# Causal masking of the gated cross-attention: mask moved from the decay exponent to the query-key products, with their PSUM evacuation moved from ScalarE to VectorE

A Trainium2 kernel in raw Bass, reviewed for correctness before it was run.

## The reference

~~~python
import numpy as np
import jax
import jax.numpy as jnp
def _softmax(x, axis=-1):
    return jax.nn.softmax(x, axis=axis)
def _gelu(x):
    return jax.nn.gelu(x, approximate=True)
def _silu(x):
    return jax.nn.silu(x)
def _sigmoid(x):
    return jax.nn.sigmoid(x)
def _layernorm(x, axis=-1, eps=1e-05):
    m = jnp.mean(x, axis=axis, keepdims=True)
    v = jnp.var(x, axis=axis, keepdims=True)
    return (x - m) / jnp.sqrt(v + eps)
def _scatter_add(tgt, idx, src, axis=0):
    return tgt.at[idx].add(src)
def _segment_sum(src, seg, n):
    return jax.ops.segment_sum(src, seg, n)
kernel_name = 'mk_decoder_preln_d1_seqx_r4_d82642'
def setup_inputs(seed: int=0):
    np.random.seed(seed)
    _w = jnp.asarray
    def _rec_inputs():
        import jax
        import jax.numpy as jnp
        _rk = jax.random.key(seed)
        x = -0.0005207 + 1.001 * jax.random.normal(jax.random.fold_in(_rk, 1), (128, 128, 256), jnp.float32)
        _lenS = 128 - jax.random.randint(jax.random.fold_in(_rk, 7), (128,), 0, max(1, 128 // 4) + 1, jnp.int32)
        _lenS2 = 128 - jax.random.randint(jax.random.fold_in(_rk, 8), (128,), 0, max(1, 128 // 4) + 1, jnp.int32)
        _ctx_1024P = jax.random.normal(jax.random.fold_in(_rk, 11), (128, 16, 256), jnp.float32)
        _ctx_1024c = jax.random.dirichlet(jax.random.fold_in(_rk, 511), 0.3 * jnp.ones((16,), jnp.float32), (128, 128))
        _ctx_1024t = jnp.einsum('bsk,bkd->bsd', _ctx_1024c, _ctx_1024P)
        _ctx_1024t = _ctx_1024t * jax.lax.rsqrt(jnp.mean(jnp.square(_ctx_1024t)) + 1e-12) * 0.953939
        ctx_1024 = -0.000514642 + 1.00011 * (_ctx_1024t + 0.3 * jax.random.normal(jax.random.fold_in(_rk, 611), (128, 128, 256), jnp.float32))
        return (x, ctx_1024)
    x, ctx_1024 = _rec_inputs()
    def _L0_attn_setup():
        import jax, jax.numpy as jnp
        import numpy as np
        SPS_AMPLIFY = 1.5
        SPS_DAMPEN = 0.3
        SPS_DEEP_QUESTION = 0.1
        SPS_EXCLAIM = 0.85
        SPS_QUESTION = 0.25
        SPS_SUPER_EXCLAIM = 0.95
        B, S, D = (4, 512, 256)
        NUM_HEADS = 16
        HEAD_DIM = D // NUM_HEADS
        SCALE = HEAD_DIM ** (-0.5)
        def sps_pro(x):
            xn = jax.nn.sigmoid(x)
            mult = jnp.where(xn > SPS_SUPER_EXCLAIM, 2.0, jnp.where(xn > SPS_EXCLAIM, SPS_AMPLIFY, jnp.where(xn < SPS_DEEP_QUESTION, 0.1, jnp.where(xn < SPS_QUESTION, SPS_DAMPEN, 1.0))))
            return x * mult
        key = jax.random.key(seed)
        k0, k1, k2, k3, k4 = jax.random.split(key, 5)
        s = 1.0 / np.sqrt(D)
        return {'x': jax.random.normal(k0, (B, S, D), dtype=jnp.float32), 'W_qkv': jax.random.uniform(k1, (D, 3 * D), dtype=jnp.float32, minval=-s, maxval=s), 'b_qkv': jax.random.uniform(k2, (3 * D,), dtype=jnp.float32, minval=-s, maxval=s), 'W_proj': jax.random.uniform(k3, (D, D), dtype=jnp.float32, minval=-s, maxval=s), 'b_proj': jax.random.uniform(k4, (D,), dtype=jnp.float32, minval=-s, maxval=s)}
    _L0_attn_all = _L0_attn_setup()
    _L0_attn_in = {k: v for k, v in _L0_attn_all.items() if k in ('W_qkv', 'b_qkv', 'W_proj', 'b_proj')}
    del _L0_attn_all
    def _L0_xattn_setup():
        import jax, jax.numpy as jnp
        import numpy as np
        DIM = 256
        HEADS = 8
        HEAD_DIM = DIM // HEADS
        TAU = HEAD_DIM ** 0.5
        BS, SEQ = (1, 512)
        key = jax.random.key(seed)
        kq, kk, kv, kb = jax.random.split(key, 4)
        q = jax.random.normal(kq, (BS, SEQ, DIM), jnp.float32)
        k = jax.random.normal(kk, (BS, SEQ, DIM), jnp.float32)
        v = jax.random.normal(kv, (BS, SEQ, DIM), jnp.float32)
        Wi_w = jnp.zeros((HEADS, 3 * DIM), jnp.float32)
        Wi_b = 0.1 * jax.random.normal(kb, (HEADS,), jnp.float32)
        Wf_w = jnp.zeros((HEADS, 3 * DIM), jnp.float32)
        Wf_b = jnp.linspace(3.0, 6.0, HEADS, dtype=jnp.float32)
        gn_w = jnp.ones((DIM,), jnp.float32)
        gn_b = jnp.zeros((DIM,), jnp.float32)
        return {'q': q, 'k': k, 'v': v, 'Wi_w': Wi_w, 'Wi_b': Wi_b, 'Wf_w': Wf_w, 'Wf_b': Wf_b, 'gn_w': gn_w, 'gn_b': gn_b}
    _L0_xattn_all = _L0_xattn_setup()
    _L0_xattn_in = {k: v for k, v in _L0_xattn_all.items() if k in ('Wi_w', 'Wi_b', 'Wf_w', 'Wf_b', 'gn_w', 'gn_b')}
    del _L0_xattn_all
    def _L0_ffn_setup():
        import jax, jax.numpy as jnp
        import numpy as np
        LORA_DIM = 16
        LORA_TOKEN_INDEX = 1
        B, S, D, H = (4, 512, 256, 1024)
        key = jax.random.key(seed)
        ks = jax.random.split(key, 6)
        x = jax.random.normal(ks[0], (B, S, D), dtype=jnp.float32)
        W1 = jax.random.normal(ks[1], (H, D), dtype=jnp.float32) * 0.02
        b1 = jnp.zeros((H,), dtype=jnp.float32)
        W2 = jax.random.normal(ks[2], (D, H), dtype=jnp.float32) * 0.02
        b2 = jnp.zeros((D,), dtype=jnp.float32)
        scale = jnp.asarray(0.001, dtype=jnp.float32)
        return {'x': x, 'W1': W1, 'b1': b1, 'W2': W2, 'b2': b2, 'scale': scale}
    _L0_ffn_all = _L0_ffn_setup()
    _L0_ffn_in = {k: v for k, v in _L0_ffn_all.items() if k in ('W1', 'b1', 'W2', 'b2', 'scale')}
    del _L0_ffn_all
    return {'x': x, 'ctx_1024': ctx_1024, 'L0_attn_W_qkv': _L0_attn_in['W_qkv'], 'L0_attn_b_qkv': _L0_attn_in['b_qkv'], 'L0_attn_W_proj': _L0_attn_in['W_proj'], 'L0_attn_b_proj': _L0_attn_in['b_proj'], 'L0_xattn_Wi_w': _L0_xattn_in['Wi_w'], 'L0_xattn_Wi_b': _L0_xattn_in['Wi_b'], 'L0_xattn_Wf_w': _L0_xattn_in['Wf_w'], 'L0_xattn_Wf_b': _L0_xattn_in['Wf_b'], 'L0_xattn_gn_w': _L0_xattn_in['gn_w'], 'L0_xattn_gn_b': _L0_xattn_in['gn_b'], 'L0_ffn_W1': _L0_ffn_in['W1'], 'L0_ffn_b1': _L0_ffn_in['b1'], 'L0_ffn_W2': _L0_ffn_in['W2'], 'L0_ffn_b2': _L0_ffn_in['b2'], 'L0_ffn_scale': _L0_ffn_in['scale']}
def reference(x, ctx_1024, L0_attn_W_qkv, L0_attn_b_qkv, L0_attn_W_proj, L0_attn_b_proj, L0_xattn_Wi_w, L0_xattn_Wi_b, L0_xattn_Wf_w, L0_xattn_Wf_b, L0_xattn_gn_w, L0_xattn_gn_b, L0_ffn_W1, L0_ffn_b1, L0_ffn_W2, L0_ffn_b2, L0_ffn_scale):
    import jax
    import jax.numpy as jnp
    def _L0_attn_ref(x, W_qkv, b_qkv, W_proj, b_proj):
        import jax, jax.numpy as jnp
        import numpy as np
        SPS_AMPLIFY = 1.5
        SPS_DAMPEN = 0.3
        SPS_DEEP_QUESTION = 0.1
        SPS_EXCLAIM = 0.85
        SPS_QUESTION = 0.25
        SPS_SUPER_EXCLAIM = 0.95
        B, S, D = (4, 512, 256)
        NUM_HEADS = 16
        HEAD_DIM = D // NUM_HEADS
        SCALE = HEAD_DIM ** (-0.5)
        def sps_pro(x):
            xn = jax.nn.sigmoid(x)
            mult = jnp.where(xn > SPS_SUPER_EXCLAIM, 2.0, jnp.where(xn > SPS_EXCLAIM, SPS_AMPLIFY, jnp.where(xn < SPS_DEEP_QUESTION, 0.1, jnp.where(xn < SPS_QUESTION, SPS_DAMPEN, 1.0))))
            return x * mult
        qkv = jnp.einsum('bsd,de->bse', x, W_qkv) + b_qkv
        q, k, v = jnp.split(qkv, 3, axis=-1)
        attn = jnp.einsum('bsd,btd->bst', q, k) * SCALE
        attn = sps_pro(attn)
        attn = jax.nn.softmax(attn, axis=-1)
        out = jnp.einsum('bst,btd->bsd', attn, v)
        out = jnp.einsum('bsd,de->bse', out, W_proj) + b_proj
        return out
    def _L0_xattn_ref(q, k, v, Wi_w, Wi_b, Wf_w, Wf_b, gn_w, gn_b):
        import jax, jax.numpy as jnp
        import numpy as np
        DIM = 256
        HEADS = 8
        HEAD_DIM = DIM // HEADS
        TAU = HEAD_DIM ** 0.5
        BS, SEQ = (1, 512)
        bs, seq, dim = q.shape
        gate_in = jnp.concatenate([q, k, v], axis=-1)
        itilde = jnp.einsum('bsd,hd->bhs', gate_in, Wi_w) + Wi_b[None, :, None]
        ftilde = jnp.einsum('bsd,hd->bhs', gate_in, Wf_w) + Wf_b[None, :, None]
        csum = jnp.cumsum(jax.nn.log_sigmoid(ftilde), axis=-1)
        Fmat = csum[..., :, None] - csum[..., None, :]
        mask = jnp.tril(jnp.ones((seq, seq), dtype=bool))
        F_act = jnp.where(mask, Fmat, -jnp.inf)
        Dtilde = F_act + itilde[..., None, :]
        max_d = jnp.max(Dtilde, axis=-1, keepdims=True)
        D = jnp.exp(Dtilde - max_d)
        qh = q.reshape(bs, seq, HEADS, HEAD_DIM).transpose(0, 2, 1, 3)
        kh = k.reshape(bs, seq, HEADS, HEAD_DIM).transpose(0, 2, 1, 3)
        vh = v.reshape(bs, seq, HEADS, HEAD_DIM).transpose(0, 2, 1, 3)
        Ctilde = jnp.einsum('bhid,bhjd->bhij', qh, kh) * D / TAU
        maxit = jnp.maximum(jnp.abs(jnp.sum(Ctilde, axis=-1, keepdims=True)), jnp.exp(-max_d))
        Htilde = jnp.einsum('bhij,bhjd->bhid', Ctilde, vh) / (maxit + 1e-06)
        x = Htilde.transpose(0, 2, 1, 3).reshape(bs * seq, HEADS, HEAD_DIM)
        mean = jnp.mean(x, axis=-1, keepdims=True)
        var = jnp.var(x, axis=-1, keepdims=True)
        xn = (x - mean) / jnp.sqrt(var + 1e-05)
        out = xn.reshape(bs * seq, DIM) * gn_w + gn_b
        return out.reshape(bs, seq, DIM)
    def _L0_ffn_ref(x, W1, b1, W2, b2, scale):
        import jax, jax.numpy as jnp
        import numpy as np
        LORA_DIM = 16
        LORA_TOKEN_INDEX = 1
        B, S, D, H = (4, 512, 256, 1024)
        Bx, Sx, Dx = x.shape
        Hx = W1.shape[0]
        lt = jax.lax.dynamic_slice_in_dim(x, LORA_TOKEN_INDEX, LORA_DIM, axis=1)
        even = lt[:, ::2, :]
        odd = lt[:, 1::2, :]
        m1 = (even[:, :4, :, None] * odd[:, :4, None, :]).reshape(Bx, Hx, Dx)
        m2 = (even[:, 4:, :, None] * odd[:, 4:, None, :]).reshape(Bx, Dx, Hx)
        h = jnp.einsum('bsd,hd->bsh', x, W1) + scale * jnp.einsum('bsd,bhd->bsh', x, m1) + b1
        h = jax.nn.gelu(h, approximate=False)
        out = jnp.einsum('bsh,oh->bso', h, W2) + scale * jnp.einsum('bsh,boh->bso', h, m2) + b2
        return out
    x = x + _L0_attn_ref(_layernorm(x, axis=-1), L0_attn_W_qkv, L0_attn_b_qkv, L0_attn_W_proj, L0_attn_b_proj)
    x = x + _L0_xattn_ref(_layernorm(x, axis=-1), ctx_1024, ctx_1024, L0_xattn_Wi_w, L0_xattn_Wi_b, L0_xattn_Wf_w, L0_xattn_Wf_b, L0_xattn_gn_w, L0_xattn_gn_b)
    x = x + _L0_ffn_ref(_layernorm(x, axis=-1), L0_ffn_W1, L0_ffn_b1, L0_ffn_W2, L0_ffn_b2, L0_ffn_scale)
    return x
_drawn_inputs = setup_inputs
def setup_inputs(seed=0):
    import zlib
    import numpy as np
    out = dict(_drawn_inputs(seed))
    spreads = {'L0_xattn_Wi_w': (0.0, 0.1),
     'L0_xattn_Wf_w': (0.0, 0.1),
     'L0_xattn_gn_w': (1.0, 0.2),
     'L0_xattn_gn_b': (0.0, 0.1),
     'L0_ffn_b1': (0.0, 0.365),
     'L0_ffn_b2': (0.0, 0.1)}
    factors = {'L0_xattn_Wi_b': 64.0}
    for name, (base, spread) in spreads.items():
        noise = np.random.default_rng([zlib.crc32(name.encode()), seed]).standard_normal(out[name].shape)
        drawn = base * np.exp(spread * noise) if base else spread * noise
        out[name] = jnp.asarray(drawn.astype(out[name].dtype))
    for name, factor in factors.items():
        out[name] = (out[name] * factor).astype(out[name].dtype)
    return out
~~~

## The kernel before

This version passed the check below.

Parts that the change does not touch are left out, as marked.

~~~python
from contextlib import ExitStack
import math
import numpy as np
import concourse.bass as bass
from concourse import mybir
F32 = mybir.dt.float32
BF16 = mybir.dt.bfloat16
F32R = mybir.dt.float32r
ACT = mybir.ActivationFunctionType
ALU = mybir.AluOpType
AX_X = mybir.AxisListType.X
P = 128
D = 256
S = 128
G = 4
N = G * S
KD = D // P
HID = 1024
KH = HID // P
HEADS = 8
HD = D // HEADS
R = 4
CB = 4
U = D // CB
EPS = 1e-5
SCALE = (D // 16) ** -0.5
TAU = math.sqrt(HD)
LN_TAU = math.log(TAU)
BIAS_ROW = R
ORDER = (0, 2, 4, 6, 1, 3, 5, 7)
CLAMP = 1e12
BANDS = (-math.log(9.0), -math.log(3.0), math.log(17.0 / 3.0), math.log(19.0))
EXP_SET = "natural_log_exp_and_others"
class Counter:
    def __init__(self, handle, per, base=0):
        self.h, self.per, self.base = handle, per, base
    def at(self, it, k):
        return it * self.per + (self.base + k)
class Chain(Counter):
    def start(self, it):
        self.it, self.k = it, 0
    def link(self, eng, ins):
        self.k += 1
        ins.then_inc(self.h, 1)
        eng.wait_ge(self.h, self.at(self.it, self.k))
    def mark(self, ins):
        self.k += 1
# ... lines 48 to 53 left out
def build(nc, x, ctx_in, W_qkv, b_qkv, W_proj, b_proj, Wi_w, Wi_b, Wf_w, Wf_b, gn_w, gn_b,
          W1, b1, W2, b2, scale, out):
    NG = x.shape[0] // G
    STEPS = NG + 2
    LAST = STEPS - 1
    ctx = ExitStack()
    with ctx:
        def sb(name, shape, dt=F32):
            return ctx.enter_context(nc.sbuf_tensor(name, shape, dt))
        def sem(name):
            return ctx.enter_context(nc.semaphore(name))
        opened = []
        def per_step(name, per, base=None):
            c = Counter(sem(name), per, 1 if base is None else base)
            if base is None:
                opened.append(c)
            return c
# ... lines 71 to 77 left out
        gnw_b = sb("gnw_b", [P, D])
        gnb_b = sb("gnb_b", [P, D])
        sc_b = sb("sc_b", [P, 1])
        b1c = sb("b1c", [P, KH])
        WgT = sb("WgT", [P, 4, 32])
        gbias = sb("gbias", [P, 1])
        W1h = sb("W1h", [P, KD, HID], F32R)
        W1l = sb("W1l", [P, KD, HID], F32R)
        W2f = sb("W2f", [P, KH, D])
        own_t = sb("own_t", [P, 2 * G])
        own_g = sb("own_g", [P, G])
        sel_t = sb("sel_t", [P, 2 * G, R])
        sel_g = sb("sel_g", [P, G, CB * R])
        bias_row = sb("bias_row", [P, 1])
        pick = sb("pick", [96, 32], BF16)
        ident_h = sb("ident_h", [P, P], BF16)
        later = sb("later", [P, P], BF16)
        onehot = sb("onehot", [P, HEADS, 32])
        sel_i = sb("sel_i", [P, 32])
        sel_f = sb("sel_f", [P, 32])
        sel_nf = sb("sel_nf", [P, 32])
        ones = sb("ones", [P, P])
        lntau = sb("lntau", [P, 1])
        xin = sb("xin", [P, G, D])
        xn1 = sb("xn1", [P, G, D])
        xn1T = sb("xn1T", [P, KD, N])
        qT = sb("qT", [P, KD, N])
        rowterm = sb("rowterm", [P, G])
        sc = sb("sc", [P, N])
        band_a = sb("band_a", [P, N])
        band_b = sb("band_b", [P, N])
        y = sb("y", [P, N])
# ... lines 110 to 112 left out
        PT = sb("PT", [P, N])
# ... lines 114 to 116 left out
        xn2T = sb("xn2T", [P, KD, N])
        QKs = sb("QKs", [P, G, HEADS, P])
        ctxn = sb("ctxn", [P, G, D])
        ctxT = sb("ctxT", [P, KD, N])
# ... lines 121 to 133 left out
        emT = sb("emT", [P, 32])
        dx = [qT[:, i, :] for i in range(2)]
        C = sb("C", [P, 2, HEADS, P])
        HS = sb("HS", [P, 2, 3 * P])
        HT = sb("HT", [P, 2, 3 * P])
# ... lines 139 to 151 left out
        Z = sb("Z", [P, KD, R, 32])
        Zo = sb("Zo", [P, KD, 32])
        E = sb("E", [P, P])
        T = sb("T", [P, 2, N])
# ... lines 156 to 167 left out
        def bank(name):
            return ctx.enter_context(nc.psum_tensor(name, [P, 512], F32))
        TAB = [bank("TA"), bank("TB")]
        UAB = [bank("UA"), bank("UB")]
        DD = bank("DD")
        QQ = bank("QQ")
        PV = bank("PV")
        GT = bank("GT")
        UP = UAB + [PV, TAB[1]]
        QKB = [TAB[0], QQ, GT, DD]
        DB = [DD, QQ]
        PB = [PV, UAB[1]]
        OB = [UAB[0], UAB[0], UAB[1], UAB[0]]
        w1n = [xn3T[:, :, :].rearrange("p a b -> p (a b)").rearrange("p (q d) -> p q d", q=4), vc[:, :, :]]
        w2n = [t[:, :, :].rearrange("p a b -> p (a b)") for t in (ctxT, qT)]
        stage = QKs[:, :, :, :].rearrange("p a b c -> p (a b c)")
        wn = stage[:, 0:1536].rearrange("p (k e) -> p k e", k=KD)
        wT = stage[:, 1536:3072].rearrange("p (w k d) -> p w k d", w=3, k=KD)
# ... lines 186 to 264 left out
        zo_ok = per_step("zo_ok", 1)
        c_ok = per_step("c_ok", 2 * G)
        x2_ok = per_step("x2_ok", G)
        hred_ok = per_step("hred_ok", G)
# ... lines 269 to 279 left out
        o_g = out.rearrange("(g b) s d -> g s b d", b=G)
        row = lambda a: a.rearrange("(o n) -> o n", o=1).broadcast_to([P, a.shape[0]])
        block = ctx.enter_context(nc.Block())
        @block.sync
        def _(sp):
            def load(dst, src, signal=s_load):
                sp.dma_start(dst, src, allow_slow_non_contiguous=True).then_inc(signal, 16)
            sp.dma_start(xin[:, :, :], x_g[0]).then_inc(x_loaded.h, 16)
            load(wn, W_qkv.rearrange("(k p) e -> p k e", p=P), s_load_a)
# ... lines 289 to 331 left out
            for it in range(2):
                step(it, min(it + 1, NG - 1), it, 0)
            with sp.Fori(2, NG - 1) as it:
                step(it, it + 1, it, it - 2)
            for it in range(NG - 1, LAST):
                step(it, NG - 1, min(it, NG - 1), it - 2)
            ev_rows(LAST)
            sp.wait_ge(ot_ok.h, ot_ok.at(LAST, G))
            sp.dma_start(o_g[NG - 1], ot[:, :, :]).then_inc(stored.h, 16)
            sp.wait_ge(x_loaded.h, x_loaded.at(LAST, 0))
            sp.wait_ge(e_loaded.h, e_loaded.at(LAST, 0))
            sp.wait_ge(ctx_loaded.h, ctx_loaded.at(LAST, 0))
            sp.wait_ge(stored.h, stored.at(STEPS, 0))
        @block.gpsimd
        def _(pool):
            for c in opened:
                pool.sem_inc(c.h, 1)
            pool.memset(ident[:, :], 0.0).then_inc(s_idz, 1)
            pool.memset(sel_i[:, :], 0.0)
            pool.memset(ident_h[:, :], 0.0)
            pool.memset(later[:, :], 0.0)
            pool.memset(sel_f[:, :], 0.0)
            pool.memset(sel_nf[:, :], 0.0)
            pool.memset(pick[:, :], 0.0)
            pool.memset(onehot[:, :, :], 0.0).then_inc(s_idz, 1)
            pool.wait_ge(s_idz, 2)
            pool.affine_select(out=ident[:, :], in_=ident[:, :], compare_op=ALU.not_equal, fill=1.0,
                               base=0, pattern=[[-1, P]], channel_multiplier=1).then_inc(s_ident, 1)
            for t, base, val in ((sel_i, 0, 1.0), (sel_f, -8, 1.0), (sel_nf, -8, -1.0)):
                v = t[:, :].rearrange("p (b h) -> p b h", b=G)
                pool.affine_select(out=v, in_=v, compare_op=ALU.not_equal, fill=val, base=base,
                                   pattern=[[-32, G], [-1, 8]], channel_multiplier=1)
            pool.affine_select(out=pick[0:32, :], in_=pick[0:32, :], compare_op=ALU.not_equal, fill=1.0,
                               base=0, pattern=[[-1, 32]], channel_multiplier=1)
            pool.affine_select(out=ident_h[:, :], in_=ident_h[:, :], compare_op=ALU.not_equal, fill=1.0,
                               base=0, pattern=[[-1, P]], channel_multiplier=1)
            pool.affine_select(out=later[:, :], in_=later[:, :], compare_op=ALU.is_ge, fill=-1e30,
                               base=0, pattern=[[1, P]], channel_multiplier=-1)
            pool.memset(onehot[:, 0:4, 0:1], 1.0)
            pool.memset(onehot[:, 4:8, 1:2], 1.0)
            pool.memset(ones[:, :], 1.0)
            pool.memset(lntau[:, :], LN_TAU)
            pool.memset(bias_row[:, :], 0.0)
            pool.memset(sel_t[:, :, :], 0.0)
            pool.memset(sel_g[:, :, :], 0.0).then_inc(s_idz, 1)
            pool.wait_ge(s_idz, 3)
            pool.affine_select(out=bias_row[:, :], in_=bias_row[:, :], compare_op=ALU.not_equal, fill=1.0,
                               base=-BIAS_ROW, pattern=[[-1, 1]], channel_multiplier=1)
            v = sel_t[:, :, :].rearrange("p (j b) r -> p j b r", j=2)
            pool.affine_select(out=v, in_=v, compare_op=ALU.not_equal, fill=1.0, base=0,
                               pattern=[[-4, 2], [-8, G], [-32, R]], channel_multiplier=1)
            v = sel_g[:, :, :].rearrange("p b (c r) -> p b c r", c=CB)
            pool.affine_select(out=v, in_=v, compare_op=ALU.not_equal, fill=1.0, base=0,
                               pattern=[[-8, G], [-32, CB], [-1, R]], channel_multiplier=1)
            for t in (WgT, x2, xn2, xn3, x3, Z, Zo, E, Ev, em):
                pool.memset(t[tuple([slice(None)] * len(t.shape))], 0.0)
            pool.memset(gbias[:, :], 0.0).then_inc(s_zero, 1)
            pool.wait_ge(s_set_v, SETUP_V)
            def step(it):
# ... lines 391 to 393 left out
                pool.wait_ge(xn3l_ok.h, xn3l_ok.at(it, 2))
                pool.tensor_tensor(xg[:, :, :], x2[:, :, :], gnb_b[:, :].unsqueeze(1).broadcast_to([P, G, D]),
                                   ALU.add).then_inc(xg_ok.h, 1)
                pool.wait_ge(x_loaded.h, x_loaded.at(it, 0))
                pool.wait_ge(xn_ok[1].h, xn_ok[1].at(it, 0))
                pool.wait_ge(xg_ok.h, xg_ok.at(it, 1))
                pool.tensor_tensor(x2[:, :, :], xin[:, :, :], cvp[:, :].unsqueeze(1).broadcast_to([P, G, D]),
                                   ALU.add).then_inc(xb_ok.h, 1)
                pool.wait_ge(hmean_ok.h, hmean_ok.at(it, 0))
                pool.wait_ge(pv_mm.h, pv_mm.at(it, 0))
                pool.tensor_tensor(vc[:, :, :].rearrange("p b (h d) -> p (b h) d", h=HEADS),
                                   ctxn[:, :, :].rearrange("p b (h d) -> p (b h) d", h=HEADS),
                                   hmean[:, :].unsqueeze(2).broadcast_to([P, G * HEADS, HD]),
                                   ALU.subtract).then_inc(vc_ok.h, 1)
                for b in range(G):
# ... lines 409 to 413 left out
        def _(act):
# ... lines 415 to 425 left out
            def evac(it, mm, ok, banks, dst, free):
                for c in range(KD):
                    act.wait_ge(mm.h, mm.at(it, c + 1))
                    if c == 0:
                        for f in free:
                            act.wait_ge(f.h, f.at(it, f.per))
                    act.activation(dst[:, c, :], banks[c][:, :], ACT.Copy).then_inc(ok.h, 1)
            def evac_xn1T(it):
                evac(it, xn1T_mm, xn1T_ok, TAB, xn1T, [score_mm])
            def evac_xn2T(it):
                for c in range(KD):
                    act.wait_ge(xn2T_mm.h, xn2T_mm.at(it, c + 1))
                    if c == 0:
                        act.wait_ge(gate_mm.h, gate_mm.at(it, 0))
                        act.wait_ge(qk_mm.h, qk_mm.at(it, 0))
                    act.activation(xn2T[:, c, :], DB[1 - c][:, :], ACT.Copy).then_inc(xn2T_ok.h, 1)
            def evac_ctxT(it):
                evac(it, ctxT_mm, ctxT_ok, [QQ, DD], ctxT, [qk_mm])
            def evac_qT(it, m):
                act.wait_ge(qT_mm.h, qT_mm.at(it, m + 1))
                act.wait_ge(score_mm.h, score_mm.at(it, 1))
                act.wait_ge(c_ok.h, c_ok.at(it, 2 * G))
                act.activation(qT[:, m, :], TAB[m][:, :], ACT.Identity, bias=cq[:, m:m + 1]).then_inc(qT_ok.h, 1)
            evac_xn1T(-1)
# ... lines 450 to 452 left out
            def step(it, last=False):
                a.start(it)
                for c in range(KD):
                    act.wait_ge(xn3T_mm.h, xn3T_mm.at(it, c + 1))
                    if c == 0:
                        act.wait_ge(down_mm.h, down_mm.at(it, 0))
                    act.activation(xn3T[:, c, :], (QQ, DD)[c][:, :], ACT.Copy).then_inc(xn3T_ok.h, 1)
                for c in range(KD):
                    act.activation(xn3h[:, c, :], (QQ, DD)[c][:, :], ACT.Copy).then_inc(xn3h_ok.h, 1)
                act.wait_ge(x3_ok.h, x3_ok.at(it, 0))
                act.wait_ge(stored.h, stored.at(it, 0))
                act.activation(ot[:, :, :], x3[:, :, :], ACT.Copy).then_inc(xf_ok.h, 1)
                if not last:
                    act.wait_ge(score_mm.h, score_mm.at(it, 1))
                    act.wait_ge(rowterm_ok.h, rowterm_ok.at(it, 1))
                    for b in range(G):
                        ins = act.activation(sc[:, b * S:(b + 1) * S], TAB[0][:, b * S:(b + 1) * S], ACT.Identity,
                                             bias=rowterm[:, b:b + 1], scale=SCALE)
                    ins.then_inc(sc_ok.h, 1)
                    evac_xn2T(it)
                    act.wait_ge(gate_ok.h, gate_ok.at(it, 1))
                    a.link(act, act.activation(gabs[:, :], gate[:, :], ACT.Abs))
                    a.link(act, act.activation(lsig[:, :], gabs[:, :], ACT.Exp, scale=-1.0))
                    act.activation(gabs[:, :], lsig[:, :], ACT.Ln, bias=1.0).then_inc(lnsig_ok.h, 1)
                act.preload_act_table(ACT.Gelu)
                def keep_qk(t):
                    act.wait_ge(qk_mm.h, qk_mm.at(it, t + 1))
                    if t == 0:
                        act.wait_ge(c_ok.h, c_ok.at(it, 0))
                    for r in range(4):
                        act.activation(QKs[:, 2 * t:2 * t + 2, r::4, :],
                                       QKB[r][:, :].rearrange("p (b f i) -> p b f i", b=2, f=2), ACT.Copy)\
                            .then_inc(QKs_ok.h, 1)
                for i, hc in enumerate(ORDER):
                    if i == 4 and not last:
                        keep_qk(0)
                        keep_qk(1)
                    act.wait_ge(up_mm.h, up_mm.at(it, i + 1))
                    act.activation(hs_all[:, hc, :], UP[i % 4][:, :], ACT.Gelu, bias=b1c[:, hc:hc + 1])\
                        .then_inc(h_ok.h, 1)
                if last:
                    return
                act.preload_act_table_set(EXP_SET)
                def dexp(b, hf):
                    act.wait_ge(d_mm.h, d_mm.at(it, 2 * b + hf + 1))
                    act.wait_ge(c_ok.h, c_ok.at(it, max(2 * b + hf - 1, 0)))
                    act.activation(dx[hf], DB[hf][:, :], ACT.Exp)\
                        .then_inc(dexp_ok.h, 1)
                def hs(b):
                    act.wait_ge(pv_mm.h, pv_mm.at(it, b + 1))
                    act.wait_ge(ht_mm.h, ht_mm.at(it, max(b - 1, 0)))
                    act.activation(HS[:, b % 2, :], PB[b % 2][:, 0:3 * P], ACT.Copy).then_inc(HS_ok.h, 1)
                def ht(b):
                    act.wait_ge(ht_mm.h, ht_mm.at(it, b + 1))
                    if b >= 2:
                        act.wait_ge(ng_ok.h, ng_ok.at(it, b - 1))
                        act.wait_ge(hred_ok.h, hred_ok.at(it, b - 1))
                    act.activation(HT[:, b % 2, :], PB[b % 2][:, 0:3 * P], ACT.Copy).then_inc(HT_ok.h, 1)
                    act.wait_ge(HT_ok.h, HT_ok.at(it, b + 1))
                    act.wait_ge(hred_ok.h, hred_ok.at(it, b))
# ... lines 513 to 519 left out
                def px_copy(m):
                    act.wait_ge(px_mm.h, px_mm.at(it, m + 1))
                    act.activation(pxT[:, m, :], TAB[m][:, :], ACT.Copy).then_inc(px_ok.h, 1)
                def PT_copy():
                    act.wait_ge(PT_mm.h, PT_mm.at(it, 1))
                    act.activation(PT[:, :], TAB[1][:, :], ACT.Copy).then_inc(PT_ok.h, 1)
                act.wait_ge(md_ok.h, md_ok.at(it, 1))
                act.activation(em[0:32, :], em[0:32, :], ACT.Exp, scale=-1.0, bias=lntau[0:32, :]).then_inc(em_ok.h, 1)
# ... lines 528 to 558 left out
            with act.Fori(0, LAST) as it:
                step(it)
            step(LAST, last=True)
        @block.vector
        def _(dve):
# ... lines 564 to 672 left out
            def step(it, last=False):
# ... lines 674 to 677 left out
                for k in range(KD):
                    ins = dve.tensor_scalar(Z[:, k, :, 0:32:4].rearrange("p r (b j) -> p r b j", j=2),
                                            tokens[:, k, :, 2:2 + 2 * R:2].rearrange("p b r -> p r b")
                                            .unsqueeze(3).broadcast_to([P, R, G, 2]),
                                            sc_b[:, 0:1], None, ALU.mult)
                ins.then_inc(z_ok.h, 1)
# ... lines 684 to 686 left out
                for c in range(KD):
                    dve.wait_ge(xn3h_ok.h, xn3h_ok.at(it, c + 1))
                    dve.tensor_tensor(xn3l[:, c, :], xn3T[:, c, :], xn3h[:, c, :].bitcast(F32), ALU.subtract)\
                       .then_inc(xn3l_ok.h, 1)
                if not last:
                    row_terms(it, link)
                dve.wait_ge(gram_mm.h, gram_mm.at(it, 1))
                dve.wait_ge(up_mm.h, up_mm.at(it, 0))
                for j in range(2):
                    dve.tensor_tensor(T[:, j, :].rearrange("p (b s) -> p b s", b=G),
                                      GT[:, :].rearrange("p (b s) -> p b s", b=G),
                                      own_t[:, G * j:G * j + G].unsqueeze(2).broadcast_to([P, G, S]),
                                      ALU.mult).then_inc(t_ok.h, 1)
                if not last:
                    dve.wait_ge(gate_mm.h, gate_mm.at(it, 1))
                    dve.tensor_scalar(gate[:, :], GT[:, 0:P], gbias[:, 0:1], None, ALU.add).then_inc(gate_ok.h, 1)
                if not last:
                    dve.wait_ge(lnsig_ok.h, lnsig_ok.at(it, 1))
                    link(dve.scalar_tensor_tensor(lsig[:, :], gate[:, :], 0.0, gabs[:, :], ALU.min, ALU.subtract))
                    dve.tensor_tensor_scan(csum[:, :], ones[:, :], lsig[:, :], 0.0, ALU.mult, ALU.add)\
                       .then_inc(csum_ok.h, 1)
                if not last:
                    dve.wait_ge(sc_ok.h, sc_ok.at(it, 1))
                    band_lo = v.mark(dve.tensor_scalar(band_a[:, :], sc[:, :], BANDS[0], 0.3, ALU.is_ge, ALU.mult))
                    band_hi = v.mark(dve.tensor_scalar(band_b[:, :], sc[:, :], BANDS[3], None, ALU.is_gt))
                    dve.wait_ge(sel_mm.h, sel_mm.at(it, 1))
                    dve.tensor_copy(acs[:, :], DD[0:32, 0:2 * P]).then_inc(acs_ok.h, 1)
                    dve.wait_ge(v.h, v.upto(band_lo))
                    band_lo = v.mark(dve.scalar_tensor_tensor(band_a[:, :], sc[:, :], BANDS[1], band_a[:, :],
                                                              ALU.is_ge, ALU.max))
                    dve.wait_ge(acs_ok.h, acs_ok.at(it, 1))
                    run_max = v.mark(dve.tensor_tensor_scan(am[:, 1, :], acs[:, 0:P], acs[:, 0:P], -3e38,
                                                            ALU.max, ALU.max))
                    dve.tensor_copy(am[:, 0, :], acs[:, 0:P])
                    dve.wait_ge(v.h, v.upto(band_hi))
                    band_hi = v.mark(dve.scalar_tensor_tensor(band_b[:, :], sc[:, :], BANDS[2], band_b[:, :],
                                                              ALU.is_gt, ALU.add))
                    dve.wait_ge(v.h, v.upto(run_max))
                    dve.wait_ge(em_mm.h, em_mm.at(it, 0))
                    arg = v.mark(dve.tensor_tensor(em[0:32, :], am[:, 1, :], acs[:, P:2 * P], ALU.add))
                    dve.wait_ge(v.h, v.upto(band_hi))
                    band = v.mark(dve.scalar_tensor_tensor(band_a[:, :], band_b[:, :], 0.5, band_a[:, :],
                                                           ALU.mult, ALU.add))
                    dve.wait_ge(v.h, v.upto(arg))
                    neg = v.mark(dve.tensor_scalar(am[:, 1, :], am[:, 1, :], -1.0, None, ALU.mult))
                    dve.tensor_scalar(em[0:32, :], em[0:32, :], -25.0, None, ALU.max).then_inc(md_ok.h, 1)
                    dve.wait_ge(v.h, v.upto(band))
                    scores = v.mark(dve.scalar_tensor_tensor(y[:, :], band_a[:, :], 0.1, sc[:, :], ALU.max, ALU.mult))
                    dve.wait_ge(d_mm.h, d_mm.at(it, 0))
                    dve.wait_ge(v.h, v.upto(neg))
                    hi = v.mark(dve.tensor_copy(parts[0:32, :, :], am[:, :, :]))
                    dve.wait_ge(v.h, v.upto(scores))
                    top = v.mark(dve.tensor_reduce(nmx[:, :], y[:, :].rearrange("p (b t) -> p b t", b=G), AX_X, ALU.max))
                    dve.wait_ge(v.h, v.upto(hi))
                    rest = v.mark(dve.tensor_tensor(amr[:, :, :], am[:, :, :], parts[0:32, :, :], ALU.subtract))
                    dve.wait_ge(v.h, v.upto(top))
                    dve.tensor_scalar(nmx[:, :], nmx[:, :], -1.0, None, ALU.mult).then_inc(y_ok.h, 1)
                    dve.wait_ge(v.h, v.upto(rest))
                    link(dve.tensor_copy(am2[:, :, :], amr[:, :, :]))
                    dve.tensor_copy(parts[32:64, :, :], am2[:, :, :])
                    dve.tensor_tensor(parts[64:96, :, :], amr[:, :, :], am2[:, :, :], ALU.subtract)\
                       .then_inc(parts_ok.h, 1)
                def o_out(b):
                    dve.wait_ge(adapt_mm.h, adapt_mm.at(it, b + 1))
                    if b == 0:
                        dve.wait_ge(xf_ok.h, xf_ok.at(it, 1))
                    dve.tensor_tensor(ot[:, b, :], OB[b][:, 0:D], ot[:, b, :], ALU.add).then_inc(ot_ok.h, 1)
                def gT_copy():
                    dve.wait_ge(gT_mm.h, gT_mm.at(it, 1))
                    dve.wait_ge(adapt_mm.h, adapt_mm.at(it, 0))
                    dve.scalar_tensor_tensor(gT[:, :].rearrange("p (b s) -> p b s", b=G),
                                             GT[:, :].rearrange("p (b s) -> p b s", b=G), bias_row[:, 0:1],
                                             own_g[:, :].unsqueeze(2).broadcast_to([P, G, S]),
                                             ALU.add, ALU.mult).then_inc(gT_ok.h, 1)
                if last:
                    gT_copy()
                    for b in range(G):
                        o_out(b)
                    return
                def weigh_qk(b, hf):
                    k = 2 * b + hf
                    dve.wait_ge(dexp_ok.h, dexp_ok.at(it, k + 1))
                    dve.wait_ge(QKs_ok.h, QKs_ok.at(it, 4 * (b // 2) + 4))
                    dve.wait_ge(pv_mm.h, pv_mm.at(it, max(b - 1, 0)))
                    dve.tensor_tensor(C[:, b % 2, 4 * hf:4 * hf + 4, :].rearrange("p h i -> p (h i)"), dx[hf],
                                      QKs[:, b, 4 * hf:4 * hf + 4, :].rearrange("p h i -> p (h i)"), ALU.mult)\
                        .then_inc(c_ok.h, 1)
                def head_sums(b):
                    dve.wait_ge(HT_ok.h, HT_ok.at(it, b + 1))
                    cd = cden[:, 8 * b:8 * b + 8].rearrange("p (e g) -> p e g", e=2)
                    sums = HT[:, b % 2, D:D + P].rearrange("p (g e) -> p e g", g=4)[:, 0:2, :]
                    link(dve.scalar_tensor_tensor(cd, sums, -1.0,
                                                  emT[:, 8 * b:8 * b + 8].rearrange("p (e g) -> p e g", e=2),
                                                  ALU.mult, ALU.max))
                    dve.tensor_tensor(cd, cd, sums, ALU.max)
                    dve.wait_ge(sq_ok.h, sq_ok.at(it, b + 1))
                    dve.tensor_reduce(v32[:, 8 * b:8 * b + 8], sq[:, :].rearrange("p (h d) -> p h d", h=HEADS),
                                      AX_X, ALU.add).then_inc(hred_ok.h, 1)
                def add_x2(b):
                    dve.wait_ge(wv_mm.h, wv_mm.at(it, b // 2 + 1))
                    if b == 0:
# ... lines 788 to 820 left out
                dve.wait_ge(hred_ok.h, hred_ok.at(it, G))
                link(dve.tensor_scalar(cden[:, :], cden[:, :], TAU * 1e-6, CLAMP, ALU.add, ALU.min))
                link(dve.scalar_tensor_tensor(cden[:, :], cden[:, :], EPS, cden[:, :], ALU.mult, ALU.mult))
                dve.scalar_tensor_tensor(harg[:, :], v32[:, :], 1.0 / HD, cden[:, :], ALU.mult, ALU.add)\
# ... lines 825 to 833 left out
                heads = Ng[:, :, :].rearrange("p b (h d) -> p (b h) d", h=HEADS)
                normed = v.mark(dve.tensor_tensor(heads, heads, hrs[:, :].unsqueeze(2).broadcast_to(
                    [P, G * HEADS, HD]), ALU.mult))
                dve.wait_ge(xg_ok.h, xg_ok.at(it, 1))
# ... lines 838 to 864 left out
        def _(pe):
# ... lines 866 to 940 left out
            def step(it, last=False):
# ... lines 942 to 970 left out
                def up(i):
# ... lines 972 to 979 left out
                    for w, xt in ((W1h, xn3h), (W1l, xn3h), (W1h, xn3l)):
                        for k in range(KD):
                            if i == 0 and xt is xn3l:
                                pe.wait_ge(xn3l_ok.h, xn3l_ok.at(it, k + 1))
                            pe.matmul(UP[i % 4][:, :], w[:, k, hc * P:(hc + 1) * P], xt[:, k, :],
                                      start=(w is W1h and xt is xn3h and k == 0), stop=False)
                def up_adapter(j):
                    pe.wait_ge(t_ok.h, t_ok.at(it, j + 1))
                    if j == 0:
                        pe.wait_ge(e_loaded.h, e_loaded.at(it, 0))
                    for r in range(R):
                        pe.matmul(UP[r][:, :], E[32 * r:32 * r + 32, :], T[32 * r:32 * r + 32, j, :],
                                  start=False, stop=True).then_inc(up_mm.h, 1)
                def qk(t):
                    if t == 0:
# ... lines 995 to 999 left out
                    else:
                        pe.wait_ge(QKs_ok.h, QKs_ok.at(it, 4))
                    for b in range(2):
                        tok = slice((2 * t + b) * S, (2 * t + b + 1) * S)
                        for f in range(2):
                            for r in range(4):
                                lane = slice(32 * r, 32 * r + 32)
                                ins = pe.matmul(QKB[r][:, (2 * b + f) * P:(2 * b + f + 1) * P],
                                                ctxT[lane, f, tok], xn2T[lane, f, tok], start=True, stop=True)
                    ins.then_inc(qk_mm.h, 1)
                for i in range(4):
                    up(i)
                    if i == 0 and not last:
                        turn_xn2(it)
                    elif i == 1 and not last:
                        gates()
                up_adapter(0)
                if not last:
                    pe.wait_ge(csum_ok.h, csum_ok.at(it, 1))
                    pe.matmul(DD[0:32, 0:P], sel_i[:, :], gate[:, :], start=True, stop=False)
                    pe.matmul(DD[0:32, 0:P], sel_nf[:, :], csum[:, :], start=False, stop=True)
                    pe.matmul(DD[0:32, P:2 * P], sel_f[:, :], csum[:, :], start=True, stop=True).then_inc(sel_mm.h, 1)
                for i in range(4, KH):
                    up(i)
                    if not last and i in (4, 6):
                        qk(i // 2 - 2)
                up_adapter(1)
                def down(b):
                    if b == 1 or b == 3:
                        pe.wait_ge(ot_ok.h, ot_ok.at(it, (b + 1) // 2))
                    elif b == 2 and not last:
                        pe.wait_ge(HT_ok.h, HT_ok.at(it, G))
                    for i, k in enumerate(ORDER):
                        if b == 0 and i >= 4:
                            pe.wait_ge(h_ok.h, h_ok.at(it, i + 1))
                        elif b == 0 and i == 0:
                            pe.wait_ge(h_ok.h, h_ok.at(it, 5))
                        ins = pe.matmul(OB[b][:, 0:D], hs_all[:, k, b * S:(b + 1) * S], W2f[:, k, :],
                                        start=(i == 0), stop=(i == KH - 1))
                    ins.then_inc(down_mm.h, 1)
                def low_rank():
                    pe.wait_ge(zo_ok.h, zo_ok.at(it, 1))
                    if not last:
                        pe.wait_ge(emT_ok.h, emT_ok.at(it, 1))
                    pe.wait_ge(h_ok.h, h_ok.at(it, KH))
# ... lines 1045 to 1049 left out
                def adapt(b):
                    if b == 0:
                        pe.wait_ge(gT_ok.h, gT_ok.at(it, 1))
                        pe.wait_ge(ev_loaded.h, ev_loaded.at(it, R * G * 16))
                    pe.matmul(OB[b][:, 0:D], gT[:, b * S:(b + 1) * S], Ev[:, :], start=False, stop=True,
                              skip_group_check=True).then_inc(adapt_mm.h, 1)
                if last:
                    low_rank()
                    for b in range(G):
                        down(b)
                        adapt(b)
                    return
                def decay(b, hf):
                    k = 2 * b + hf
                    pe.wait_ge(dexp_ok.h, dexp_ok.at(it, max(k - 1, 0)))
                    if k == 0:
                        pe.wait_ge(QKs_ok.h, QKs_ok.at(it, 8))
                        pe.wait_ge(parts_ok.h, parts_ok.at(it, 1))
                    h0 = HEADS * b + 4 * hf
                    pe.matmul(DB[hf][:, :], parts[:, 0, :], pick[:, h0:h0 + 4].unsqueeze(2).broadcast_to([96, 4, P]),
                              start=True, stop=True)
                    pe.matmul(DB[hf][:, :], ident_h[:, :], later[:, :].unsqueeze(1).broadcast_to([P, 4, P]),
                              start=False, stop=True, skip_group_check=True)
                    for h in range(4):
                        ins = pe.matmul(DB[hf][:, h * P:(h + 1) * P], pick[:, h0 + h:h0 + h + 1].broadcast_to([96, P]), parts[:, 1, :],
                                        start=False, stop=True, skip_group_check=True)
                    ins.then_inc(d_mm.h, 1)
                def pv(b):
                    pe.wait_ge(HT_ok.h, HT_ok.at(it, max(b - 1, 0)))
                    pe.wait_ge(c_ok.h, c_ok.at(it, 2 * b + 2))
                    if b == 0:
                        pe.wait_ge(vc_ok.h, vc_ok.at(it, 1))
                    elif b == 1:
                        pe.wait_ge(h_ok.h, h_ok.at(it, 6))
                    bank = PB[b % 2]
                    for h in range(HEADS):
                        q = 32 * (h % 4)
                        pe.matmul(bank[q:q + 32, 2 * P:3 * P], onehot[:, h, :], C[:, b % 2, h, :],
                                  start=(h < 4), stop=(h >= 4))
                    for h in range(HEADS):
                        q = 32 * (h % 4)
                        ins = pe.matmul(bank[q:q + 32, (h // 4) * P:(h // 4 + 1) * P], vc[:, b, HD * h:HD * h + HD],
                                        C[:, b % 2, h, :], start=True, stop=True)
                    ins.then_inc(pv_mm.h, 1)
                def turn_h(b):
# ... lines 1095 to 1098 left out
                def turn_em():
                    pe.wait_ge(em_ok.h, em_ok.at(it, 1))
                    pe.wait_ge(QKs_ok.h, QKs_ok.at(it, 8))
                    pe.transpose(GT[:, 0:P], em[:, :], ident[:, :]).then_inc(em_mm.h, 1)
                def turn_probs():
# ... lines 1104 to 1107 left out
                def mix(m):
                    pe.wait_ge(PT_ok.h, PT_ok.at(it, 1))
                    for b in range(G):
                        ins = pe.matmul(TAB[m][:, b * S:(b + 1) * S], xn1[:, b, m * P:(m + 1) * P],
                                        PT[:, b * S:(b + 1) * S], start=True, stop=True)
                    ins.then_inc(px_mm.h, 1)
                def values(b):
# ... lines 1115 to 1162 left out
LOADS_A = 6
LOADS = 2 * KD + CB + 3
V_WT = 7 + 2 + 1
V_BIAS = V_WT + 2 + 2 + 2 + 4
V_W1 = V_BIAS + 4
V_TAB = V_W1 + 8 + 1 + 2 + 3
SETUP_V = V_TAB + 8 + 4 + 1
def kernel(**inputs):
# ... lines 1171 to 1177 left out
    for name in names:
# ... lines 1179 to 1182 left out
        args.append(nc.dram_tensor(name, a.shape, mybir.dt.from_np(a.dtype), kind="ExternalInput").ap())
    out = nc.dram_tensor("out", arrays["x"].shape, F32, kind="ExternalOutput").ap()
# ... lines 1185 to 1188 left out
~~~

## The change

The version drops the extra bfloat16 matmul that added -1e30 to future positions in every decay tile. A 0/1 matrix `past` is instead multiplied into the query-key products as they leave PSUM, so masking costs no separate instruction. That evacuation, `keep_qk`, moves from ScalarE to VectorE, which frees ScalarE between the Gelu activations. Since the exponent of a future position is no longer pushed down, `weigh_qk` caps the decay factor at `LARGE` before multiplying by the zeroed product.

~~~diff
--- before.py
+++ after.py
@@ -28,8 +28,9 @@
 LN_TAU = math.log(TAU)
 BIAS_ROW = R
 ORDER = (0, 2, 4, 6, 1, 3, 5, 7)
 CLAMP = 1e12
+LARGE = 1e30
 BANDS = (-math.log(9.0), -math.log(3.0), math.log(17.0 / 3.0), math.log(19.0))
 EXP_SET = "natural_log_exp_and_others"
 class Counter:
     def __init__(self, handle, per, base=0):
@@ -89,10 +90,9 @@
         sel_t = sb("sel_t", [P, 2 * G, R])
         sel_g = sb("sel_g", [P, G, CB * R])
         bias_row = sb("bias_row", [P, 1])
         pick = sb("pick", [96, 32], BF16)
-        ident_h = sb("ident_h", [P, P], BF16)
-        later = sb("later", [P, P], BF16)
+        past = sb("past", [P, P])
         onehot = sb("onehot", [P, HEADS, 32])
         sel_i = sb("sel_i", [P, 32])
         sel_f = sb("sel_f", [P, 32])
         sel_nf = sb("sel_nf", [P, 32])
@@ -347,10 +347,9 @@
             for c in opened:
                 pool.sem_inc(c.h, 1)
             pool.memset(ident[:, :], 0.0).then_inc(s_idz, 1)
             pool.memset(sel_i[:, :], 0.0)
-            pool.memset(ident_h[:, :], 0.0)
-            pool.memset(later[:, :], 0.0)
+            pool.memset(past[:, :], 1.0)
             pool.memset(sel_f[:, :], 0.0)
             pool.memset(sel_nf[:, :], 0.0)
             pool.memset(pick[:, :], 0.0)
             pool.memset(onehot[:, :, :], 0.0).then_inc(s_idz, 1)
@@ -362,11 +361,9 @@
                 pool.affine_select(out=v, in_=v, compare_op=ALU.not_equal, fill=val, base=base,
                                    pattern=[[-32, G], [-1, 8]], channel_multiplier=1)
             pool.affine_select(out=pick[0:32, :], in_=pick[0:32, :], compare_op=ALU.not_equal, fill=1.0,
                                base=0, pattern=[[-1, 32]], channel_multiplier=1)
-            pool.affine_select(out=ident_h[:, :], in_=ident_h[:, :], compare_op=ALU.not_equal, fill=1.0,
-                               base=0, pattern=[[-1, P]], channel_multiplier=1)
-            pool.affine_select(out=later[:, :], in_=later[:, :], compare_op=ALU.is_ge, fill=-1e30,
+            pool.affine_select(out=past[:, :], in_=past[:, :], compare_op=ALU.is_ge, fill=0.0,
                                base=0, pattern=[[1, P]], channel_multiplier=-1)
             pool.memset(onehot[:, 0:4, 0:1], 1.0)
             pool.memset(onehot[:, 4:8, 1:2], 1.0)
             pool.memset(ones[:, :], 1.0)
@@ -474,20 +471,9 @@
                     a.link(act, act.activation(gabs[:, :], gate[:, :], ACT.Abs))
                     a.link(act, act.activation(lsig[:, :], gabs[:, :], ACT.Exp, scale=-1.0))
                     act.activation(gabs[:, :], lsig[:, :], ACT.Ln, bias=1.0).then_inc(lnsig_ok.h, 1)
                 act.preload_act_table(ACT.Gelu)
-                def keep_qk(t):
-                    act.wait_ge(qk_mm.h, qk_mm.at(it, t + 1))
-                    if t == 0:
-                        act.wait_ge(c_ok.h, c_ok.at(it, 0))
-                    for r in range(4):
-                        act.activation(QKs[:, 2 * t:2 * t + 2, r::4, :],
-                                       QKB[r][:, :].rearrange("p (b f i) -> p b f i", b=2, f=2), ACT.Copy)\
-                            .then_inc(QKs_ok.h, 1)
                 for i, hc in enumerate(ORDER):
-                    if i == 4 and not last:
-                        keep_qk(0)
-                        keep_qk(1)
                     act.wait_ge(up_mm.h, up_mm.at(it, i + 1))
                     act.activation(hs_all[:, hc, :], UP[i % 4][:, :], ACT.Gelu, bias=b1c[:, hc:hc + 1])\
                         .then_inc(h_ok.h, 1)
                 if last:
@@ -705,8 +691,15 @@
                     link(dve.scalar_tensor_tensor(lsig[:, :], gate[:, :], 0.0, gabs[:, :], ALU.min, ALU.subtract))
                     dve.tensor_tensor_scan(csum[:, :], ones[:, :], lsig[:, :], 0.0, ALU.mult, ALU.add)\
                        .then_inc(csum_ok.h, 1)
                 if not last:
+                    def keep_qk(t):
+                        dve.wait_ge(qk_mm.h, qk_mm.at(it, t + 1))
+                        for r in range(4):
+                            dve.tensor_tensor(QKs[:, 2 * t:2 * t + 2, r::4, :],
+                                              QKB[r][:, :].rearrange("p (b f i) -> p b f i", b=2, f=2),
+                                              past[:, :].unsqueeze(1).unsqueeze(1).broadcast_to([P, 2, 2, P]),
+                                              ALU.mult).then_inc(QKs_ok.h, 1)
                     dve.wait_ge(sc_ok.h, sc_ok.at(it, 1))
                     band_lo = v.mark(dve.tensor_scalar(band_a[:, :], sc[:, :], BANDS[0], 0.3, ALU.is_ge, ALU.mult))
                     band_hi = v.mark(dve.tensor_scalar(band_b[:, :], sc[:, :], BANDS[3], None, ALU.is_gt))
                     dve.wait_ge(sel_mm.h, sel_mm.at(it, 1))
@@ -732,8 +725,9 @@
                     dve.tensor_scalar(em[0:32, :], em[0:32, :], -25.0, None, ALU.max).then_inc(md_ok.h, 1)
                     dve.wait_ge(v.h, v.upto(band))
                     scores = v.mark(dve.scalar_tensor_tensor(y[:, :], band_a[:, :], 0.1, sc[:, :], ALU.max, ALU.mult))
                     dve.wait_ge(d_mm.h, d_mm.at(it, 0))
+                    keep_qk(0)
                     dve.wait_ge(v.h, v.upto(neg))
                     hi = v.mark(dve.tensor_copy(parts[0:32, :, :], am[:, :, :]))
                     dve.wait_ge(v.h, v.upto(scores))
                     top = v.mark(dve.tensor_reduce(nmx[:, :], y[:, :].rearrange("p (b t) -> p b t", b=G), AX_X, ALU.max))
@@ -745,8 +739,9 @@
                     link(dve.tensor_copy(am2[:, :, :], amr[:, :, :]))
                     dve.tensor_copy(parts[32:64, :, :], am2[:, :, :])
                     dve.tensor_tensor(parts[64:96, :, :], amr[:, :, :], am2[:, :, :], ALU.subtract)\
                        .then_inc(parts_ok.h, 1)
+                    keep_qk(1)
                 def o_out(b):
                     dve.wait_ge(adapt_mm.h, adapt_mm.at(it, b + 1))
                     if b == 0:
                         dve.wait_ge(xf_ok.h, xf_ok.at(it, 1))
@@ -767,10 +762,11 @@
                     k = 2 * b + hf
                     dve.wait_ge(dexp_ok.h, dexp_ok.at(it, k + 1))
                     dve.wait_ge(QKs_ok.h, QKs_ok.at(it, 4 * (b // 2) + 4))
                     dve.wait_ge(pv_mm.h, pv_mm.at(it, max(b - 1, 0)))
-                    dve.tensor_tensor(C[:, b % 2, 4 * hf:4 * hf + 4, :].rearrange("p h i -> p (h i)"), dx[hf],
-                                      QKs[:, b, 4 * hf:4 * hf + 4, :].rearrange("p h i -> p (h i)"), ALU.mult)\
+                    dve.scalar_tensor_tensor(C[:, b % 2, 4 * hf:4 * hf + 4, :].rearrange("p h i -> p (h i)"), dx[hf], LARGE,
+                                             QKs[:, b, 4 * hf:4 * hf + 4, :].rearrange("p h i -> p (h i)"),
+                                             ALU.min, ALU.mult)\
                         .then_inc(c_ok.h, 1)
                 def head_sums(b):
                     dve.wait_ge(HT_ok.h, HT_ok.at(it, b + 1))
                     cd = cden[:, 8 * b:8 * b + 8].rearrange("p (e g) -> p e g", e=2)
@@ -1067,10 +1063,8 @@
                         pe.wait_ge(parts_ok.h, parts_ok.at(it, 1))
                     h0 = HEADS * b + 4 * hf
                     pe.matmul(DB[hf][:, :], parts[:, 0, :], pick[:, h0:h0 + 4].unsqueeze(2).broadcast_to([96, 4, P]),
                               start=True, stop=True)
-                    pe.matmul(DB[hf][:, :], ident_h[:, :], later[:, :].unsqueeze(1).broadcast_to([P, 4, P]),
-                              start=False, stop=True, skip_group_check=True)
                     for h in range(4):
                         ins = pe.matmul(DB[hf][:, h * P:(h + 1) * P], pick[:, h0 + h:h0 + h + 1].broadcast_to([96, P]), parts[:, 1, :],
                                         start=False, stop=True, skip_group_check=True)
                     ins.then_inc(d_mm.h, 1)
~~~

## The check

The check is the build for the chip, then a run in the instruction-level simulator with its race detector on. The run must end, and the outputs must be finite and agree with the reference within bounds. The ways it can end:

A. it passes
B. a data race: two accesses to the same memory (SBUF, PSUM or DRAM) that nothing orders, a PSUM bank conflict among them
C. a semaphore race: a wait that different increments can meet, or an increment or clear that is not ordered with a wait and can change what the wait sees
D. deadlock or hang: instructions wait on each other for ever, whether the build finds the cycle, the simulator stops, or the run times out
E. NaN or inf turns up in an output or on the way
F. wrong values: finite, but they differ from the reference by more than the check allows
G. a read of memory that was never written or still holds another tile's data, or an access out of bounds
H. the build refuses the kernel: no space, an operand or instruction that the hardware rules do not allow, or a check of the builder such as low-precision accumulation
I. the chip stops the program with an error

## The review, before the run

**Exponent range (highest risk).** `decay` now leaves a_j − runmax_i in `DB[hf]` for every pair, where a_j = itilde_j − csum_j. For j ≤ i this is at most zero. For j > i it can be positive and grows with the decay accumulated between i and j.

- `Wf_w` has spread 0.1 over 768 inputs, and keys and values are the same context. So ftilde has a standard deviation near sqrt(2.56 + 5.12) ≈ 2.8 around a head bias of 3 to 6.
- The 16 shared prototypes give each batch its own mean shift, with a standard deviation near 1.1.
- For head 0 the typical loss is about 0.33 per step, or about 43 over 128 steps.
- A batch shifted by −2.5 sigma has a mean near 0.15 and loses about 1.1 per step, or about 140 to 150 in total. The spread of itilde adds several more.
- fp32 exp overflows above 88.7. Over 128 batches, several tiles should cross it.

`act.activation(dx[hf], DB[hf][:, :], ACT.Exp)` then writes +inf into `dx`. The old −1e30 made these entries exactly 0. The cap comes one instruction later, on VectorE: `dx[hf], LARGE, ..., ALU.min, ALU.mult`. Arithmetically, min(inf, 1e30) · 0 = 0, so C and the output would be right. The infinity is nevertheless stored by ScalarE and read by VectorE. A simulator that demands finite intermediates stops there. Capping the exponent before Exp would have avoided this.

**Mask orientation: safe.** `ctxT` is stationary, so partitions are keys and the free axis is queries. `pattern=[[1, P]], channel_multiplier=-1` with `is_ge` keeps i ≥ j, the same predicate as the removed `later`.

**Shapes: safe.** The output `QKs[:, 2*t:2*t+2, r::4, :]`, the PSUM view and the broadcast `past` are all [P,2,2,P], three free dimensions each. Only one input is in PSUM. Heads r and r+4 match f = 0 and 1.

**`past` initialisation: probably safe.** Its memset precedes `pool.wait_ge(s_idz, 2)`. Its select precedes the `gbias` memset that raises `s_zero`. VectorE's setup wait is not shown, but VectorE must already wait for later Pool work such as `sel_t` and `bias_row`.

**QKs ordering: safe.** Writer and reader are now both on VectorE. The read waits `QKs_ok.at(it, 4 * (b // 2) + 4)`. Across iterations, the removed `c_ok` wait is replaced by VectorE order and the many later waits on its own increments. `dexp` keeps its own `c_ok` wait.

**QKs_ok counts: safe.** There are four increments per `keep_qk`, eight per step, all from one engine. `keep_qk` uses no `v.mark`, so the chain totals are unchanged.

**Deadlock: none found.** `keep_qk(0)` needs `qk(0)`, which follows `up(4)` and needs only Gelu 0. `acs_ok`, `gate_ok` and `t_ok` are raised earlier on VectorE. `qk(1)` waits `QKs_ok.at(it, 4)`, given by `keep_qk(0)`. `keep_qk(1)` sits after `parts_ok` and holds nothing that `qk(1)` needs.

**PSUM banks: safe where visible.** The QKB banks are TA, QQ, GT and DD. The Gelus meanwhile use UA, UB, PV and TB. `decay` and `turn_em` wait `QKs_ok.at(it, 8)`. `mix(0)` rewrites TA, presumably after these in TensorE order; that sequence is not shown. `pv(0)` reuses PV only after `c_ok`, which follows `dexp` and hence every Gelu.

**Accumulation: safe.** The first decay matmul has `start=True` over all 512 columns, and the four later ones add to it.

**Space: safe.** One 128×128 fp32 tile replaces two bfloat16 ones.

**Kept values: safe.** Unmasked factors are at most about 1, so the cap never touches them.

The place that deserves the least trust is the uncapped Exp into `dx`.

A 0.39, B 0.03, C 0.01, D 0.02, E 0.50, F 0.02, G 0.01, H 0.01, I 0.01

Forecast: E.

## The result

The version produced NaN or inf.

~~~text
NonfiniteError: dt.float32@DD_set:[[512, 128], [1, 512]]_acted has 2 nonfinite elements, 0.0030517578125%
~~~

## Why

**The fault.** Three places work together, the second of them unchanged.

- `decay` loses the matmul of `ident_h` with `later`, which added -1e30 at every key j later than query i.
- `dexp` is unchanged and still runs `act.activation(dx[hf], DB[hf][:, :], ACT.Exp)` over the whole bank, future positions included.
- The replacement bound, `dx[hf], LARGE, ..., ALU.min, ALU.mult` in `weigh_qk`, acts on the result of that Exp, on another engine and after `dexp_ok`.

**The arithmetic.** `DB[hf]` holds a_j − runmax_i, with the key j on partitions and the query i along the free axis. Here a_j = itilde_j − csum_j, and runmax_i is the running maximum of a up to i.

For j ≤ i the running maximum already includes a_j, so the difference is at most zero, apart from the rounding of the split in `parts`. For j > i nothing bounds it. `csum` is a running sum of log-sigmoids, all negative, so −csum_j keeps growing with j. The constant `Wi_b` of a head cancels.

fp32 Exp passes the largest finite number near an argument of 88.7. Over up to 127 steps this needs only about 0.7 of accumulated decay per step, less whatever itilde adds. In the version before, -1e30 made these entries exactly 0.

**How the message arises.** `DB = [DD, QQ]`, so the bank `DD` belongs to `hf` = 0, heads 0 to 3 of some sequence. These heads have the smaller half of `Wf_b`, so by the bias alone they forget faster than heads 4 to 7. The bank is 128 × 512 = 65536 elements, and 2 / 65536 is exactly the 0.0030517578125% printed. Two elements fit a tile whose largest differences only just exceed 88.7.

The suffix `_acted` reads as the value after the activation function. The check therefore stops at the ScalarE instruction, before `ALU.min` can run. Other ScalarE instructions also read `DD`, but those printed are Copy evacuations whose lines the change leaves alone. These copies create no infinity from finite input.

**Repair.** None is shown. The smallest that the evidence supports is to put back `ident_h`, `later`, their memsets and `affine_select`s, and this matmul in `decay`:

`pe.matmul(DB[hf][:, :], ident_h[:, :], later[:, :].unsqueeze(1).broadcast_to([P, 4, P]),`
`start=False, stop=True, skip_group_check=True)`

This is not run in combination with the rest of the change, but the version before passed with it. It removes the cause, since Exp then receives about -1e30 wherever j > i. `past` and `LARGE` become redundant.

To keep the matmul out, the exponent itself must be capped before Exp, for example by a VectorE `min` on the bank between `d_mm` and `dexp`, with its own semaphore (not run). Lowering `LARGE` cannot help, because it acts after Exp.

The move of `keep_qk` to VectorE and the multiplication by `past` have nothing to do with this message.

**Not settled.** The message does not give the loop trip, sequence, head, or the two positions. It does not say whether the elements were inf or NaN; inf follows from the arithmetic. Since the run stopped here, nothing shows whether the rest of the change, the new `keep_qk` waits among them, would have passed.

## On a chip

Probably only the checker objects to this infinity: if Exp gives +inf, or saturates to any value above 1e30, min with `LARGE` gives 1e30, and times the exact zero in `QKs` that gives 0. This rests on the code and ordinary floating-point rules. The Trainium skill's "ScalarE: Activation LUTs" gives a measured +Inf result of Exp for an infinite input but no measured value for a large finite one, and no chip run is shown.

## The review in hindsight

The review named the fault and chose the right letter. The deciding step was to ask what the unmasked exponent can be for j > i, to put numbers on the accumulated decay, and to compare them with 88.7. It then noted that "The cap comes one instruction later, on VectorE", so a correct final product does not help a check on intermediates.

Its statement "Over 128 batches, several tiles should cross it" is neither confirmed nor refuted: the run stopped at one tile with two elements. The estimate was still enough to decide, because one crossing ends the run.

The review does not explain the 0.39 left on a pass. Two points were open in it: whether these inputs really cross 88.7, which it only estimated, and whether the simulator rejects a nonfinite value that a later instruction would neutralise. It put the second as "A simulator that demands finite intermediates stops there", although ending E already names an inf "on the way". The message answers both: two elements crossed, and the check is made on the activation's own result.

## What to carry to other kernels

When a mask moves from before an exponential to after it, work out the range of the exponential's argument at the masked positions, since the mask may have been the only thing bounding it. In a causal decay form the running maximum covers only allowed positions, so future positions can exceed it by the whole accumulated decay. A cap must come before an activation that can overflow: this simulator rejected a nonfinite activation result although the next instruction would have clamped it and multiplied it by zero.
